# A change to a kernel

A Trainium2 kernel in raw Bass. Each change is traced through the code before it is run; then its result is given, and at the end why.

## The inputs

From the reference program:

~~~python
kernel_name = 'mk_vit_tower_d1_tok_img256_r4_b56edf'
~~~

The reference program's inputs, by name, type and shape:

~~~text
x: float32 [8, 64, 128, 64]
L0_tok_W: float32 [64, 1152]
L0_attn_w_qkv: float32 [64, 1536]
L0_attn_w_out: float32 [512, 64]
L0_attn_b_out: float32 [64]
L0_ffn_router_w1: float32 [64, 32]
L0_ffn_router_b1: float32 [32]
L0_ffn_router_w2: float32 [32, 6]
L0_ffn_router_b2: float32 [6]
L0_ffn_expert_w1: float32 [6, 64, 64]
L0_ffn_expert_b1: float32 [6, 64]
L0_ffn_expert_w2: float32 [6, 64, 64]
L0_ffn_expert_b2: float32 [6, 64]
L0_ffn_expert_w3: float32 [6, 64, 64]
L0_ffn_expert_b3: float32 [6, 64]
~~~

## The kernel

This version passes the check below. Parts that the changes do not touch are left out, as marked.

~~~python
from contextlib import ExitStack
import numpy as np
import concourse.bass as bass
from concourse import mybir
F32 = mybir.dt.float32
F32R = mybir.dt.float32r
ALU = mybir.AluOpType
ACT = mybir.ActivationFunctionType
AX = mybir.AxisListType
B, C, T, V = 8, 64, 128, 64
PATCH, STRIDE = 16, 8
NP = (T + STRIDE - PATCH) // STRIDE + 1
# ... lines 13 to 15 left out
P = 128
NT = TOK // P
CH = 512
NK = CH // P
H = 8
E = 6
PAIRS = E // 2
UNITS = PAIRS * 2
RH = 32
# ... lines 25 to 27 left out
WROWS = 32
# ... lines 29 to 38 left out
def value(n):
    return n.register * n.scale + n.offset if isinstance(n, Count) else n
# ... lines 41 to 64 left out
def build(nc, x, wfold, w_qkv, wqT, w_out, b_out, rw1, rb1, rw2, rb2, w1, b1, w2, b2, w3, b3,
          fold, ident, sel, lower, halves, out):
    with ExitStack() as ctx:
        def sb(name, shape, dt=F32):
            return ctx.enter_context(nc.sbuf_tensor(name, shape, dt))
        def sem(name):
            return ctx.enter_context(nc.semaphore(name))
        bank = [ctx.enter_context(nc.psum_tensor(f"bank{n}", [P, CH], F32)) for n in range(8)]
        hturn_ps, u_ps, y_ps = bank[0], bank[1], bank[2]
        xturn_ps = bank[0:2]
        wturn_ps, tok_ps = bank[3], bank[3]
# ... lines 76 to 83 stand in the diff
        tap = sb("tap", [P, 2, 4, D])
        ident_sb = sb("ident_sb", [P, P])
        wkv = sb("wkv", [P, 2 * H, D])
        wkv_h = sb("wkv_h", [P, 2 * H, D], F32R)
# ... lines 88 to 98 left out
        w2_sb = sb("w2_sb", [P, PAIRS, P])
# ... lines 100 to 110 left out
        rb1_sb = sb("rb1_sb", [RH, 1])
# ... lines 112 to 114 left out
        sel_r = sb("sel_r", [2 * WROWS, PAIRS * P], F32R)
# ... lines 116 to 118 left out
        hT = sb("hT", [P, CH])
# ... lines 120 to 123 left out
        xnT = sb("xnT", [P, 2 * CH], F32R)
# ... lines 125 to 131 left out
        moment = sb("moment", [P, CH])
# ... lines 133 to 135 left out
        h2 = sb("h2", [P, NT, D])
        h2_keep = sb("h2_keep", [P, NT, D])
        f_tok = sb("f_tok", [P, NT, D])
        f_split = sb("f_split", [P, NT, 2 * D], F32R)
        fT = sb("fT", [P, 2 * CH], F32R)
        rhid = sb("rhid", [RH, 2 * CH])
        rt = {n: sb("rt_" + n, [P, NT, E]) for n in ("logit", "shifted", "exp", "prob", "rank",
                                                     "chosen", "shifted2", "exp2", "kept", "weight")}
        rs = {n: sb("rs_" + n, [P, NT]) for n in ("max", "sum", "rsum", "pmax", "sum2", "rsum2")}
        above = sb("above", [P, NT, E, E])
        equal = sb("equal", [P, NT, E, E])
        before = sb("before", [P, NT, E, E])
        outrank = sb("outrank", [P, NT, E, E])
# ... lines 149 to 155 stand in the diff
        lnst = {s: {n: sb(f"ln{s}_{n}", [P, NT] + ([6] if n == "stats" else []))
                    for n in ("stats", "diff", "m2", "diff2", "var", "std", "rstd", "mean")}
                for s in "ab"}
        centred = sb("centred", [P, NT, D])
# ... lines 160 to 174 left out
        tok_done = sem("tok_done")
        hT_ready = sem("hT_ready")
        h_turned = sem("h_turned")
# ... lines 178 to 181 left out
        xn_turned = sem("xn_turned")
        xnT_ready = sem("xnT_ready")
# ... lines 184 to 197 left out
        h2_ready = sem("h2_ready")
        h2_kept = sem("h2_kept")
        lnb = sem("lnb")
        lnb_std = sem("lnb_std")
        f_turned = sem("f_turned")
        fT_ready = sem("fT_ready")
        rh_done = sem("rh_done")
        rh_ready = sem("rh_ready")
        logits_done = sem("logits_done")
        route = sem("route")
        route_exp = sem("route_exp")
# ... lines 209 to 211 left out
        hid1_ready = sem("hid1_ready")
        z2_done = sem("z2_done")
        wb_done = sem("wb_done")
        hid2_ready = sem("hid2_ready")
        hidw_ready = sem("hidw_ready")
        z3_done = sem("z3_done")
        outT_ready = sem("outT_ready")
        out_turned = sem("out_turned")
        out_ready = sem("out_ready")
        out_stored = sem("out_stored")
        LN_VAR = NT + 5
        LN_NORMED = NT + 9
        LN_STEPS = LN_NORMED + 2
        ROUTE_STEPS = 20
        def wait(eng, s, count):
            if isinstance(count, Count) or count > 0:
                eng.wait_ge(s, value(count))
# ... lines 229 to 242 left out
        def _(sp):
            def load_x(b):
                b = value(b)
                for j in range(2):
                    src = x[b, :, :, :].rearrange("c (m q) v -> c m (q v)", q=STRIDE)
# ... lines 248 to 259 left out
            for j in range(2):
                for half in range(2):
                    first = half * STRIDE + 4 * j
# ... lines 263 to 265 left out
            def step(i, do_t, do_a, do_b, do_c, more=True):
# ... lines 267 to 269 left out
                if do_c:
                    sp.wait_ge(out_ready, value(i))
                    for a in range(2):
                        dst = out[value(i - 1)].rearrange("(v c a k) o -> a v c (k o)", c=2, a=2, k=NK)
# ... lines 274 to 285 left out
            sp.wait_ge(out_stored, 2 * 16 * B)
        @block.tensor
        def _(pe):
# ... lines 289 to 293 left out
            for kv in range(2):
                for q in range(4):
                    last = pe.transpose(f_ps[2][:, (kv * 4 + q) * D:(kv * 4 + q + 1) * D],
                                        wkv[0:D, kv * H + 2 * q:kv * H + 2 * q + 2, :],
                                        ident_sb[0:D, 0:D])
            last.then_inc(prep_turned, 1)
            pe.wait_ge(prep_act, 1)
            for h in range(H):
                r = slice(64 * (h % 2), 64 * (h % 2) + 64)
                last = pe.matmul(bank[0][r, (h // 2) * D:(h // 2 + 1) * D], wkvT[r, 0, h // 2, :],
                                 wqT_sb[r, h // 2, :], start=True, stop=True)
            last.then_inc(prep_mul, 1)
            for h in range(H):
                r = slice(64 * (h % 2), 64 * (h % 2) + 64)
                for copy in range(2):
                    col = (h // 2) * D
                    last = pe.matmul(bank[1 + h % 2][64 * copy:64 * copy + 64, col:col + D],
                                     wkvT[r, 1, h // 2, :], wo_sb[r, h // 2, :],
                                     start=True, stop=True)
            last.then_inc(prep_mul, 1)
# ... lines 314 to 316 left out
            def tokens(b, part):
                if part == 0:
                    pe.wait_ge(x_loaded, value(160 * b + 160))
                for n in (2 * part, 2 * part + 1):
                    half, s = n // 4, n % 4
                    for c in range(2):
                        last = pe.matmul(tok_ps[64 * c:64 * c + 64, :], tap[:, half, s, :],
                                         xt[:, 8 * c + half:8 * c + half + 8, s, :],
                                         start=(n == 0), stop=(n == 7))
                if part == 3:
                    last.then_inc(tok_done, 1)
            def scaled_products(b):
                pe.wait_ge(moment_copied, value(b + 1))
                pe.wait_ge(squared, value(2 * NT * b + 2 * NT))
                for h in range(H):
                    last = pe.matmul(u_ps[64 * (h % 2):64 * (h % 2) + 64, (h // 2) * D:(h // 2 + 1) * D],
                                     moment[:, h * D:(h + 1) * D], vo[:, h % 2, h // 2, :],
                                     start=True, stop=True)
                last.then_inc(u_done, 1)
            def gate_matrix(b):
                pe.wait_ge(u_copied, value(b + 1))
                for q in range(4):
                    last = pe.matmul(g_ps[:, 0:D], qkT[:, q].rearrange("p c i -> p (c i)"),
                                     u_sb[:, q, :], start=(q == 0), stop=(q == 3))
                last.then_inc(g_done, 1)
            def attention(b):
                pe.wait_ge(g_split, value(2 * b + 2))
                for n in range(NT):
                    for g in (g_h, g_l):
                        last = pe.matmul(y_ps[:, group(n) * D:(group(n) + 1) * D],
                                         xnT[:, n * P:(n + 1) * P], g[:, :],
                                         start=(g is g_h), stop=(g is g_l))
# ... lines 349 to 354 stand in the diff
                    for k in range(NK):
                        last = pe.transpose(hturn_ps[:, k * P:(k + 1) * P], hT[:, k * P:(k + 1) * P],
                                            ident_sb[:, :])
                    last.then_inc(h_turned, 1)
                def turn_weights():
                    for k in range(NK):
# ... lines 361 to 370 stand in the diff
                        wait(pe, outT_ready, c)
                    else:
                        pe.wait_ge(hid1_ready, value(UNITS * c + u - 2))
                    for w in (w1_h, w1_l):
                        last = pe.matmul(f_ps[u % 3][:, :], w[:, pair * P:(pair + 1) * P],
# ... lines 376 to 395 stand in the diff
                        pe.matmul(z3_ps[:, :], b3_st[:, :], wT[:, :], start=True, stop=False)
                    pe.wait_ge(hidw_ready, value(UNITS * c + 2 * pair + 2))
                    for ch in range(2):
                        pe.matmul(z3_ps[64 * ch:64 * ch + 64, :], w3_sb[:, pair, :],
                                  hidw[(2 * pair + ch) % 4][:, :], start=False,
# ... lines 401 to 408 stand in the diff
                    pe.wait_ge(lnb, value(LN_STEPS * b + LN_STEPS))
                    if do_c:
                        pe.wait_ge(wT_ready, value(c + 1))
                    for ch in range(2):
                        for k in range(NK):
                            last = pe.transpose(fturn_ps[ch][:, k * P:(k + 1) * P],
                                                f_split[:, group(ch * NK + k), :].bitcast(F32),
                                                ident_sb[:, :])
                        last.then_inc(f_turned, 1)
                def router_hidden():
                    pe.wait_ge(fT_ready, value(2 * b + 2))
                    for ch in range(2):
                        for w in (rw1_h, rw1_l):
                            last = pe.matmul(rh_ps[ch][:, :], w[:, :], fT[:, ch * CH:(ch + 1) * CH],
                                             start=(w is rw1_h), stop=(w is rw1_l))
                        last.then_inc(rh_done, 1)
                def logits():
                    pe.wait_ge(rh_ready, value(2 * b + 2))
                    for n in range(NT):
                        last = pe.matmul(logit_ps[:, group(n) * 8:group(n) * 8 + E],
                                         rhid[:, n * P:(n + 1) * P], rw2_sb[:, :], start=True, stop=True)
                    last.then_inc(logits_done, 1)
                def turn_xn():
                    pe.wait_ge(lna, value(LN_STEPS * a + LN_STEPS))
                    if do_b:
                        pe.wait_ge(u_copied, value(b + 1))
                    for ch in range(2):
                        for k in range(NK):
                            last = pe.transpose(xturn_ps[ch][:, k * P:(k + 1) * P],
                                                xn_split[:, group(ch * NK + k), :].bitcast(F32),
                                                ident_sb[:, :])
                        last.then_inc(xn_turned, 1)
                def keys(n):
                    for half in range(2):
                        m = 2 * n + half
                        if m == 0:
                            pe.wait_ge(xnT_ready, value(2 * a + 2))
                        elif m == 2:
                            if do_b:
                                pe.wait_ge(h2_ready, value(b + 1))
                        elif m >= 3:
                            pe.wait_ge(squared, value(2 * NT * a + m - 2))
                        for w in (wkv_h, wkv_l):
                            last = pe.matmul(bank[m % 3][:, :], xnT[:, n * P:(n + 1) * P],
                                             w[:, half * H:(half + 1) * H, :],
                                             start=(w is wkv_h), stop=(w is wkv_l))
                        last.then_inc(kv_done, 1)
                def moments(n, a=a):
                    if n == 0:
                        if do_b:
                            pe.wait_ge(route, value(ROUTE_STEPS * b + 1))
                    pe.wait_ge(scaled_ready, value(NT * a + n + 2))
                    for tile in (n, n + 1):
# ... lines 462 to 467 stand in the diff
                    turn_weights()
                    first(0)
                if do_b:
                    moments(NT - 2, b)
                if do_c:
                    first(1)
                if do_b:
                    scaled_products(b)
                if do_c:
                    first(2)
                if do_b:
                    gate_matrix(b)
                if do_c:
                    first(3)
                    first(4)
                if do_b:
# ... lines 484 to 542 stand in the diff
        @block.scalar
        def _(act):
            for dst, src in (
                (ident_sb[:, :], ident),
# ... lines 547 to 555 left out
                (rb1_sb[:, :], rb1), (rw2_sb[:, :], rw2), (rb2_bc[:, :], rb2.partition_broadcast(P)),
                (sel_sb[:, :], sel), (lower_bc[:, :], lower.partition_broadcast(P)),
                (halves_sb[:, :], halves),
            ):
                act.dma_start(dst, src).then_inc(weights_loaded, 16)
            act.wait_ge(zeroed, 3)
            for q in range(2):
                act.dma_start(w2_sb[64 * q:64 * q + 64, :, 64 * q:64 * q + 64],
                              w2.rearrange("(p q) h f -> q h p f", q=2)[q]).then_inc(patched, 16)
                act.dma_start(rw1_sb[64 * q:64 * q + 64, 0:RH], rw1).then_inc(patched, 16)
# ... lines 566 to 568 left out
            for n in range(2):
                act.wait_ge(taps_mul, n + 1)
                nc.scalar.activation(taps_sb[:, n * CH:(n + 1) * CH], f_ps[n][0:PATCH * CG, :],
                                     ACT.Copy).then_inc(taps_copied, 1)
            act.wait_ge(prep_turned, 1)
            nc.scalar.activation(wkvT[:, :, :, :], f_ps[2][:, :].rearrange(
                "p (a q j) -> p a q j", a=2, q=4), ACT.Copy).then_inc(prep_act, 1)
            act.wait_ge(prep_mul, 2)
            nc.scalar.activation(qkT[:, :, :, :], bank[0][:, 0:4 * D].rearrange("p (q i) -> p q i", q=4)
                                 .unsqueeze(2).broadcast_to([P, 4, 2, D]), ACT.Copy,
                                 scale=1.0 / TOK).then_inc(prep_act, 1)
            for n in range(2):
                nc.scalar.activation(vo[:, n], bank[1 + n][:, 0:4 * D].rearrange(
# ... lines 582 to 587 stand in the diff
                        act.wait_ge(kv_done, value(2 * NT * a + m + 1))
                        if half == 0:
                            wait(act, reduced, NT * a + n - 3)
                        nc.scalar.activation(squares[n % 4][:, half * H:(half + 1) * H, :],
                                             bank[m % 3][:, :].rearrange("p (h d) -> p h d", d=D),
                                             ACT.Square).then_inc(squared, 1)
                def std(n):
# ... lines 595 to 610 stand in the diff
                if do_a:
                    act.wait_ge(h_turned, value(a + 1))
                    wait(act, bias_added, a)
                    wait(act, lna, LN_STEPS * a)
                    nc.scalar.activation(h_tok[:, :, :], hturn_ps[:, :].rearrange("p (g o) -> p g o", o=D),
                                         ACT.Copy).then_inc(h_ready, 1)
                if do_c:
# ... lines 618 to 629 stand in the diff
                    wait(act, g_done, b)
                    nc.scalar.activation(u_sb[:, :, :], u_ps[:, 0:4 * D].rearrange(
                        "p (q o) -> p q o", q=4), ACT.Copy).then_inc(u_copied, 1)
# ... lines 633 to 710 stand in the diff
            nc.gpsimd.memset(w2_sb[:, :, :], 0.0).then_inc(zeroed, 1)
            nc.gpsimd.memset(rw1_sb[:, :], 0.0).then_inc(zeroed, 1)
            nc.gpsimd.memset(b3_sb[:, :], 0.0).then_inc(zeroed, 1)
            pool.wait_ge(weights_loaded, 16 * 17)
            def step(i, do_t, do_a, do_b, do_c):
                a = i + 1
                if do_a:
                    pool.wait_ge(h_ready, value(a + 1))
                    wait(pool, h2_ready, a)
                    nc.gpsimd.tensor_tensor(h_bias[:, :, :], h_tok[:, :, :],
                                            bout_bc[:, :].unsqueeze(1).broadcast_to([P, NT, D]),
                                            ALU.add).then_inc(bias_added, 1)
                    for n in range(NT):
                        pool.wait_ge(rstd_ready, value((NT * a + 2 * (n // 2) + 2)))
                        wait(pool, moment_done, NT * a + n - 3)
# ... lines 726 to 732 left out
        def _(dve):
# ... lines 734 to 738 left out
            vec.tensor_reduce(wmean[:, :], wkv[:, :, :], AX.X, ALU.add, negate=True).then_inc(prep, 1)
            dve.wait_ge(prep, 2)
            vec.scalar_tensor_tensor(wkv[:, :, :], wmean[:, :].unsqueeze(2).broadcast_to([P, 2 * H, D]),
                                     1.0 / D, wkv[:, :, :], ALU.mult, ALU.add).then_inc(prep, 1)
# ... lines 743 to 748 left out
            vec.tensor_copy(sel_r[:, :], sel_sb[:, :]).then_inc(prep, 1)
# ... lines 750 to 760 left out
            for q in range(2):
                r = slice(WROWS * q, WROWS * (q + 1))
                vec.scalar_tensor_tensor(b3_st[r, D * q:D * (q + 1)], b3_l[r, :], halves_sb[r, 1:2],
                                         b3_hm[r, :], ALU.mult, ALU.add).then_inc(prep, 1)
# ... lines 765 to 767 left out
            def norm_stats(src, st, chain, base):
                for g in range(NT):
                    vec.bn_stats(st["stats"][:, g, :], src[:, g, :]).then_inc(chain, 1)
# ... lines 771 to 773 left out
                vec.tensor_tensor(st["m2"][:, :], s[:, :, 2], s[:, :, 5], ALU.add).then_inc(chain, 1)
# ... lines 775 to 778 left out
                vec.tensor_tensor(st["var"][:, :], st["m2"][:, :], st["diff2"][:, :], ALU.add).then_inc(chain, 1)
                dve.wait_ge(chain, value(base + NT + 4))
                vec.tensor_scalar(st["var"][:, :], st["var"][:, :], 1.0 / D, EPS, ALU.mult,
                                  ALU.add).then_inc(chain, 1)
# ... lines 783 to 787 left out
            def norm(dst, split, st, chain, base, std_sem, std_count):
                dve.wait_ge(std_sem, value(std_count))
                vec.reciprocal(st["rstd"][:, :], st["std"][:, :]).then_inc(chain, 1)
                dve.wait_ge(chain, value(base + NT + 8))
                vec.tensor_tensor(dst[:, :, :], centred[:, :, :], bcast_d(st["rstd"][:, :]),
                                  ALU.mult).then_inc(chain, 1)
                dve.wait_ge(chain, value(base + LN_NORMED))
                vec.tensor_copy(split[:, :, 0:D], dst[:, :, :]).then_inc(chain, 1)
# ... lines 796 to 798 left out
            def routing(b, part):
                base = ROUTE_STEPS * b
                done = [(0, 3, 14)[part]]
                def then(ins):
                    ins.then_inc(route, 1)
                    done[0] += 1
                def settle():
                    dve.wait_ge(route, value(base + done[0]))
                if part == 0:
                    dve.wait_ge(logits_done, value(b + 1))
# ... lines 809 to 814 left out
                    then(vec.tensor_tensor(rt["shifted"][:, :, :], rt["logit"][:, :, :], bcast_e(rs["max"][:, :]),
                                           ALU.subtract))
                elif part == 1:
                    dve.wait_ge(route_exp, value(2 * b + 1))
# ... lines 819 to 834 left out
                    then(vec.tensor_tensor(outrank[:, :, :, :], above[:, :, :, :], before[:, :, :, :], ALU.add))
                    settle()
                    then(vec.tensor_reduce(rt["rank"][:, :, :], outrank[:, :, :, :], AX.X, ALU.add))
                    settle()
                    then(vec.tensor_scalar(rt["chosen"][:, :, :], rt["rank"][:, :, :], 1.5, None, ALU.is_lt))
                    then(vec.tensor_tensor(rt["shifted2"][:, :, :], rt["prob"][:, :, :], bcast_e(rs["pmax"][:, :]),
                                           ALU.subtract))
                else:
                    dve.wait_ge(route_exp, value(2 * b + 2))
                    then(vec.tensor_tensor(rt["kept"][:, :, :], rt["exp2"][:, :, :], rt["chosen"][:, :, :],
                                           ALU.mult))
                    settle()
                    then(vec.tensor_reduce(rs["sum2"][:, :], rt["kept"][:, :, :], AX.X, ALU.add))
# ... lines 848 to 850 left out
                    then(vec.tensor_tensor(rt["weight"][:, :, :], rt["kept"][:, :, :], bcast_e(rs["rsum2"][:, :]),
# ... lines 852 to 854 left out
                    twice = rt["weight"][:, :, :].unsqueeze(2).broadcast_to([P, NT, 2, E])
                    then(vec.tensor_copy(parts[:, :, :, 0, :], twice))
                    settle()
                    then(vec.tensor_tensor(parts[:, :, :, 1, :], twice, parts[:, :, :, 0, :].bitcast(F32),
                                           ALU.subtract))
# ... lines 860 to 865 stand in the diff
                                      ALU.add).then_inc(reduced, 1)
                def vars_of(n):
                    dve.wait_ge(reduced, value(NT * a + n + 2))
                    vec.tensor_scalar(variance[:, n:n + 2, :], sumsq[:, n:n + 2, :], 1.0 / D, EPS,
                                      ALU.mult, ALU.add).then_inc(varred, 1)
                    dve.wait_ge(varred, value(NT * a + n + 1))
                    vec.tensor_tensor(varprod[:, n:n + 2, :], variance[:, n:n + 2, 0:H],
                                      variance[:, n:n + 2, H:2 * H], ALU.mult).then_inc(varred, 1)
                def rstd(n):
                    dve.wait_ge(std_ready, value((NT // 2) * a + n // 2 + 1))
                    vec.reciprocal(rstd_kv[:, n:n + 2, :], stdprod[:, n:n + 2, :]).then_inc(rstd_ready, 2)
                def weigh(u):
# ... lines 878 to 885 stand in the diff
                if do_b:
                    dve.wait_ge(g_done, value(b + 1))
                    wait(dve, y_done, b)
                    vec.tensor_copy(g_h[:, :], g_ps[:, 0:D]).then_inc(g_split, 1)
# ... lines 890 to 892 left out
                if do_a:
                    wait(dve, moment_done, NT * a)
                    wait(dve, scaled_ready, NT * a)
                    norm(xn, xn_split, lnst["a"], lna, LN_STEPS * a, lna_std, a + 1)
                if do_b:
                    dve.wait_ge(y_done, value(b + 1))
                    dve.wait_ge(bias_added, value(b + 1))
                    wait(dve, h2_kept, b)
                    vec.tensor_tensor(h2[:, :, :], y_ps[:, :].rearrange("p (g o) -> p g o", o=D),
                                      h_bias[:, :, :], ALU.add).then_inc(h2_ready, 1)
                    dve.wait_ge(h2_ready, value(b + 1))
                    norm_stats(h2, lnst["b"], lnb, LN_STEPS * b)
                if do_c:
                    weigh(0)
                if do_b:
                    wait(dve, f_turned, 2 * b)
# ... lines 909 to 958 stand in the diff
        "w1", "b1", "w2", "b2", "w3", "b3", "fold", "ident", "sel", "lower", "halves")
def kernel(**inputs):
    import concourse.bacc as bacc
# ... lines 962 to 964 left out
    laid = {
# ... lines 966 to 972 left out
        "rb1": g["L0_ffn_router_b1"].reshape(RH, 1),
# ... lines 974 to 993 left out
~~~

## The check

Each version is built for the chip and then run in the instruction-level simulator with its race detector on. The run must end, and the outputs must be finite and agree with the reference within bounds. A version can fail by a data race, a semaphore race, a deadlock, NaN or inf, wrong values, a read of memory that it has not written, or a refusal by the build. The simulator fills memory that was never written with NaN and refuses most reads of bytes that still belong to an earlier tile. The race detector takes semaphore waits and drains, with what follows from them, as order. Queue order serves between TensorE's matmuls and transposes, except in the row-tile case below; on another engine it does not order a compute instruction's write after an earlier compute instruction's read, whatever the distance. It also counts as data races, when nothing orders them, two engines on one PSUM bank and 32-partition quadrant, reads included; two matmuls from different row tiles of one tiling mode into one bank and quadrant; and two Pool instructions in which different Q7 cores both read or both write the same 16 partitions, the cores being counted from each operand's start partition. A wait on an engine's compute instruction covers its earlier compute instructions. Most reads of SBUF or PSUM bytes last written under another tensor's name are refused, padding included.

## Change 1, to the kernel above

~~~diff
--- before.py
+++ after.py
@@ -76,8 +76,13 @@
         g_ps, logit_ps, moment_ps = bank[4], bank[4], bank[4]
         fturn_ps = rh_ps = [bank[4], bank[3]]
         f_ps = bank[5:8]
-        z2_ps, wb_ps, z3_ps = f_ps
-        outturn_ps = wb_ps
+        z3_ps = bank[7]
+        def z2_ps(u, drain):
+            return bank[0] if drain and u % 2 else bank[5]
+        def wb_ps(u, drain):
+            return bank[1] if drain and u % 2 else bank[6]
+        def outturn_ps(drain):
+            return bank[2] if drain else bank[6]
         fold_sb = sb("fold_sb", [FOLD_K, PATCH * CG])
         wfold_sb = sb("wfold_sb", [FOLD_K, 1024])
         taps_sb = sb("taps_sb", [PATCH * CG, 1024])
@@ -149,7 +154,7 @@
         wsplit = sb("wsplit", [P, NT, WROWS], F32R)
         wT = sb("wT", [2 * WROWS, CH], F32R)
         hid1 = [sb(f"hid1_{u}", [P, CH]) for u in range(UNITS)]
-        hid2 = [sb(f"hid2_{n}", [P, CH]) for n in range(2)]
+        hid2 = [sb(f"hid2_{u}", [P, CH]) for u in range(UNITS)]
         hidw = [sb(f"hidw_{n}", [P, CH]) for n in range(4)]
         outT = sb("outT", [P, CH])
         out_sb = sb("out_sb", [P, 2, NK, D])
@@ -349,6 +354,7 @@
                 last.then_inc(y_done, 1)
             def step(i, do_t, do_a, do_b, do_c):
                 t, a, b, c = i + 2, i + 1, i, i - 1
+                drain = not do_t and not do_a
                 def turn_h():
                     pe.wait_ge(hT_ready, value(a + 1))
                     wait(pe, squared, 2 * NT * a)
@@ -361,10 +367,12 @@
                         last = pe.transpose(wturn_ps[0:2 * WROWS, k * P:(k + 1) * P],
                                             wsplit[:, 2 * k:2 * k + 2, :].bitcast(F32), ident_sb[:, :])
                     last.then_inc(w_turned, 1)
-                def first(u):
+                def first(u, c=c):
                     pair, ch = u // 2, u % 2
                     if u == 0:
                         wait(pe, hid2_ready, UNITS * c)
+                    elif u == 1 and drain and c == b:
+                        pe.wait_ge(hidw_ready, UNITS * c)
                     elif u == 1:
                         wait(pe, out_ready, c)
                     elif u == 2:
@@ -376,20 +384,24 @@
                                          fT[:, ch * CH:(ch + 1) * CH],
                                          start=(w is w1_h), stop=(w is w1_l))
                     last.then_inc(z1_done, 1)
-                def second(u):
+                def second(u, c=c):
+                    if u < 2:
+                        pe.wait_ge(hid1_ready, value(UNITS * c + 4))
+                    if drain:
+                        pe.wait_ge(hid2_ready, UNITS * c + max(u - 1, 0))
+                    elif u > 0:
+                        pe.wait_ge(hid2_ready, value(UNITS * c + u))
+                    pe.matmul(z2_ps(u, drain)[:, :], w2_sb[:, u // 2, :], hid1[u][:, :],
+                              start=True, stop=True).then_inc(z2_done, 1)
+                def spread(u):
                     pair, ch = u // 2, u % 2
                     if u == 0:
                         pe.wait_ge(hid1_ready, value(UNITS * c + 5))
-                    else:
-                        pe.wait_ge(hid2_ready, value(UNITS * c + u))
-                    pe.matmul(z2_ps[:, :], w2_sb[:, pair, :], hid1[u][:, :],
-                              start=True, stop=True).then_inc(z2_done, 1)
-                    if u == 0:
                         pe.wait_ge(wT_ready, value(c + 1))
                     else:
-                        pe.wait_ge(hidw_ready, value(UNITS * c + u))
+                        pe.wait_ge(hidw_ready, value(UNITS * c + (u - 1 if drain else u)))
                     r = slice(WROWS * ch, WROWS * ch + 2 * E)
-                    pe.matmul(wb_ps[:, :], sel_r[r, pair * P:(pair + 1) * P], wT[r, :],
+                    pe.matmul(wb_ps(u, drain)[:, :], sel_r[r, pair * P:(pair + 1) * P], wT[r, :],
                               start=True, stop=True).then_inc(wb_done, 1)
                 def third(pair):
                     if pair == 0:
@@ -401,8 +413,11 @@
                                   stop=(pair == PAIRS - 1)).then_inc(z3_done, 1)
                 def turn_out():
                     pe.wait_ge(outT_ready, value(c + 1))
+                    if drain:
+                        pe.wait_ge(h2_ready, B)
+                        pe.wait_ge(out_ready, c)
                     for k in range(NK):
-                        last = pe.transpose(outturn_ps[:, k * P:(k + 1) * P], outT[:, k * P:(k + 1) * P],
+                        last = pe.transpose(outturn_ps(drain)[:, k * P:(k + 1) * P], outT[:, k * P:(k + 1) * P],
                                             ident_sb[:, :])
                     last.then_inc(out_turned, 1)
                 def turn_f():
@@ -462,6 +477,18 @@
                         r = 64 * (tile % 2)
                         pe.matmul(moment_ps[r:r + 64, :], xn[:, group(tile), :], scaled[tile % 4][:, :, :],
                                   start=(n == 0), stop=(n == NT - 2)).then_inc(moment_done, 1)
+                if not do_a and do_t:
+                    for part in range(4):
+                        tokens(t, part)
+                    return
+                if not do_a and not do_b:
+                    turn_weights()
+                    for u in range(UNITS):
+                        spread(u)
+                        if u % 2:
+                            third(u // 2)
+                    turn_out()
+                    return
                 if do_a:
                     turn_h()
                 if do_c:
@@ -484,59 +511,78 @@
                     attention(b)
                 if do_c:
                     first(5)
-                if do_a:
-                    turn_xn()
+                if drain:
+                    for u in range(4):
+                        second(u)
+                        spread(u)
+                    third(0)
+                    turn_f()
+                    second(4)
+                    spread(4)
+                    second(5)
+                    spread(5)
+                    router_hidden()
+                    third(1)
+                    logits()
+                    third(2)
+                    first(0, b)
+                    first(1, b)
+                    turn_out()
+                    for u in range(2, UNITS):
+                        first(u, b)
+                    for u in range(UNITS):
+                        second(u, b)
+                    return
+                turn_xn()
                 if do_c:
                     second(0)
+                    spread(0)
+                keys(0)
+                if do_c:
                     second(1)
-                if do_a:
-                    keys(0)
-                    keys(1)
+                    spread(1)
+                keys(1)
                 if do_c:
                     second(2)
+                    spread(2)
                 if do_b:
                     turn_f()
-                if do_a:
-                    keys(2)
+                keys(2)
                 if do_c:
                     third(0)
                 if do_b:
                     router_hidden()
-                if do_a:
-                    keys(3)
+                keys(3)
                 if do_c:
                     second(3)
+                    spread(3)
                 if do_b:
                     logits()
+                    pe.wait_ge(rh_ready, value(2 * b + 2))
                 if do_t:
-                    if do_b:
-                        pe.wait_ge(rh_ready, value(2 * b + 2))
                     tokens(t, 0)
-                if do_a:
-                    keys(4)
+                keys(4)
                 if do_c:
                     third(1)
                     second(4)
+                    spread(4)
                 if do_t:
                     tokens(t, 1)
-                if do_a:
-                    keys(5)
-                    moments(0)
+                keys(5)
+                moments(0)
                 if do_t:
                     tokens(t, 2)
                 if do_c:
                     second(5)
-                if do_a:
-                    keys(6)
+                    spread(5)
+                keys(6)
                 if do_t:
                     tokens(t, 3)
-                if do_a:
-                    keys(7)
-                    moments(2)
+                keys(7)
                 if do_c:
                     third(2)
-                if do_a:
-                    moments(4)
+                moments(2)
+                moments(4)
                 if do_c:
                     turn_out()
             steps(pe, step)
@@ -582,6 +628,7 @@
                     "p (q o) -> p q o", q=4), ACT.Copy).then_inc(prep_act, 1)
             def step(i, do_t, do_a, do_b, do_c):
                 t, a, b, c = i + 2, i + 1, i, i - 1
+                drain = not do_t and not do_a
                 def square(n):
                     for half in range(2):
                         m = 2 * n + half
@@ -595,16 +642,43 @@
                     act.wait_ge(varred, value(NT * a + n + 2))
                     nc.scalar.activation(stdprod[:, n:n + 2, :], varprod[:, n:n + 2, :],
                                          ACT.Sqrt).then_inc(std_ready, 1)
-                def relu1(u):
+                def relu1(u, c=c):
                     act.wait_ge(z1_done, value(UNITS * c + u + 1))
                     wait(act, z2_done, UNITS * (c - 1) + u + 1)
                     nc.scalar.activation(hid1[u][:, :], f_ps[u % 3][:, :], ACT.Relu,
                                          bias=b1_sb[:, u // 2:u // 2 + 1]).then_inc(hid1_ready, 1)
-                def relu2(u):
+                def relu2(u, c=c):
                     act.wait_ge(z2_done, value(UNITS * c + u + 1))
-                    wait(act, hidw_ready, UNITS * c + u - 1)
-                    nc.scalar.activation(hid2[u % 2][:, :], z2_ps[:, :], ACT.Relu,
+                    wait(act, hidw_ready, UNITS * (c - 1) + u + 1)
+                    nc.scalar.activation(hid2[u][:, :], z2_ps(u, drain)[:, :], ACT.Relu,
                                          bias=b2_sb[:, u // 2:u // 2 + 1]).then_inc(hid2_ready, 1)
+                def keep_h2():
+                    wait(act, out_ready, c)
+                    nc.scalar.activation(h2_keep[:, :, :], h2[:, :, :], ACT.Copy).then_inc(h2_kept, 1)
+                def router_exp(count, dst, src):
+                    act.wait_ge(route, value(ROUTE_STEPS * b + count))
+                    nc.scalar.activation(rt[dst][:, :, :], rt[src][:, :, :], ACT.Exp).then_inc(route_exp, 1)
+                def copy_f():
+                    for ch in range(2):
+                        act.wait_ge(f_turned, value(2 * b + ch + 1))
+                        nc.scalar.activation(fT[:, ch * CH:(ch + 1) * CH], fturn_ps[ch][:, :],
+                                             ACT.Copy).then_inc(fT_ready, 1)
+                def router_relu():
+                    for ch in range(2):
+                        act.wait_ge(rh_done, value(2 * b + ch + 1))
+                        wait(act, logits_done, b)
+                        nc.scalar.activation(rhid[:, ch * CH:(ch + 1) * CH], rh_ps[ch][0:RH, :], ACT.Relu,
+                                             bias=rb1_sb[:, 0:1]).then_inc(rh_ready, 1)
+                def copy_out():
+                    act.wait_ge(z3_done, value(UNITS * c + UNITS))
+                    wait(act, out_turned, c)
+                    nc.scalar.activation(outT[:, :], z3_ps[:, :], ACT.Copy).then_inc(outT_ready, 1)
+                def copy_tokens():
+                    act.wait_ge(tok_done, value(t + 1))
+                    wait(act, h_turned, t)
+                    nc.scalar.activation(hT[:, :].rearrange("p (k a v) -> p a k v", k=NK, a=2),
+                                         tok_ps[:, :].rearrange("p (a k v) -> p a k v", k=NK, a=2),
+                                         ACT.Copy).then_inc(hT_ready, 1)
                 def norm_std(chain, count, st, ready):
                     act.wait_ge(chain, value(count + LN_VAR))
                     nc.scalar.activation(st["std"][:, :], st["var"][:, :], ACT.Sqrt).then_inc(ready, 1)
@@ -618,12 +692,13 @@
                     act.wait_ge(w_turned, value(c + 1))
                     wait(act, z3_done, UNITS * c)
                     nc.scalar.activation(wT[:, :], wturn_ps[0:2 * WROWS, :], ACT.Copy).then_inc(wT_ready, 1)
+                if do_c and do_b:
                     relu1(0)
                 if do_b:
                     act.wait_ge(moment_done, value(NT * b + NT))
                     wait(act, u_done, b)
                     nc.scalar.activation(moment[:, :], moment_ps[:, :], ACT.Copy).then_inc(moment_copied, 1)
-                if do_c:
+                if do_c and do_b:
                     relu1(1)
                 if do_b:
                     act.wait_ge(u_done, value(b + 1))
@@ -633,78 +708,78 @@
                 if do_a:
                     norm_std(lna, LN_STEPS * a, lnst["a"], lna_std)
                 if do_c:
-                    wait(act, out_ready, c)
-                    nc.scalar.activation(h2_keep[:, :, :], h2[:, :, :], ACT.Copy).then_inc(h2_kept, 1)
+                    keep_h2()
+                if do_c and not do_a and not do_b:
+                    copy_out()
+                    return
+                if do_t and not do_a:
+                    copy_tokens()
+                    return
+                if do_c:
                     for u in range(2, 6):
                         relu1(u)
-                if do_a:
-                    for ch in range(2):
-                        act.wait_ge(xn_turned, value(2 * a + ch + 1))
-                        nc.scalar.activation(xnT[:, ch * CH:(ch + 1) * CH], xturn_ps[ch][:, :],
-                                             ACT.Copy).then_inc(xnT_ready, 1)
-                if do_b:
-                    norm_std(lnb, LN_STEPS * b, lnst["b"], lnb_std)
-                if do_c:
+                if drain:
                     relu2(0)
                     relu2(1)
-                if do_a:
-                    square(0)
-                    square(1)
-                if do_c:
+                    norm_std(lnb, LN_STEPS * b, lnst["b"], lnb_std)
                     relu2(2)
-                if do_b:
-                    for ch in range(2):
-                        act.wait_ge(f_turned, value(2 * b + ch + 1))
-                        nc.scalar.activation(fT[:, ch * CH:(ch + 1) * CH], fturn_ps[ch][:, :],
-                                             ACT.Copy).then_inc(fT_ready, 1)
-                if do_a:
-                    square(2)
-                    std(0)
-                if do_b:
-                    for ch in range(2):
-                        act.wait_ge(rh_done, value(2 * b + ch + 1))
-                        wait(act, logits_done, b)
-                        nc.scalar.activation(rhid[:, ch * CH:(ch + 1) * CH], rh_ps[ch][0:RH, :], ACT.Relu,
-                                             bias=rb1_sb[:, 0:1]).then_inc(rh_ready, 1)
-                if do_a:
-                    square(3)
-                if do_c:
                     relu2(3)
-                if do_a:
-                    std(2)
-                if do_b:
-                    act.wait_ge(route, value(ROUTE_STEPS * b + 3))
-                    nc.scalar.activation(rt["exp"][:, :, :], rt["shifted"][:, :, :],
-                                         ACT.Exp).then_inc(route_exp, 1)
-                if do_a:
-                    square(4)
-                if do_b:
-                    act.wait_ge(route, value(ROUTE_STEPS * b + 14))
-                    nc.scalar.activation(rt["exp2"][:, :, :], rt["shifted2"][:, :, :],
-                                         ACT.Exp).then_inc(route_exp, 1)
-                if do_c:
+                    copy_f()
                     relu2(4)
-                if do_a:
-                    square(5)
-                if do_c:
                     relu2(5)
-                if do_a:
-                    square(6)
-                    std(4)
+                    router_relu()
+                    router_exp(3, "exp", "shifted")
+                    copy_out()
+                    for u in range(3):
+                        relu1(u, b)
+                    router_exp(14, "exp2", "shifted2")
+                    for u in range(3, UNITS):
+                        relu1(u, b)
+                    for u in range(UNITS):
+                        relu2(u, b)
+                    return
+                for ch in range(2):
+                    act.wait_ge(xn_turned, value(2 * a + ch + 1))
+                    nc.scalar.activation(xnT[:, ch * CH:(ch + 1) * CH], xturn_ps[ch][:, :],
+                                         ACT.Copy).then_inc(xnT_ready, 1)
+                if do_c:
+                    relu2(0)
+                if do_b:
+                    norm_std(lnb, LN_STEPS * b, lnst["b"], lnb_std)
+                square(0)
+                if do_c:
+                    relu2(1)
+                square(1)
+                if do_c:
+                    relu2(2)
+                if do_b:
+                    copy_f()
+                square(2)
+                std(0)
+                if do_b:
+                    router_relu()
+                square(3)
+                if do_c:
+                    relu2(3)
+                std(2)
+                if do_b:
+                    router_exp(3, "exp", "shifted")
+                square(4)
+                if do_c:
+                    relu2(4)
+                if do_b:
+                    router_exp(14, "exp2", "shifted2")
+                square(5)
+                if do_c:
+                    relu2(5)
+                square(6)
+                std(4)
                 if do_t:
-                    act.wait_ge(tok_done, value(t + 1))
-                    wait(act, h_turned, t)
-                    nc.scalar.activation(hT[:, :].rearrange("p (k a v) -> p a k v", k=NK, a=2),
-                                         tok_ps[:, :].rearrange("p (a k v) -> p a k v", k=NK, a=2),
-                                         ACT.Copy).then_inc(hT_ready, 1)
-                if do_a:
-                    square(7)
-                if do_c:
-                    act.wait_ge(z3_done, value(UNITS * c + UNITS))
-                    wait(act, out_turned, c)
-                    nc.scalar.activation(outT[:, :], z3_ps[:, :], ACT.Copy).then_inc(outT_ready, 1)
-                if do_a:
-                    std(6)
+                    copy_tokens()
+                square(7)
+                if do_c:
+                    copy_out()
+                std(6)
             steps(act, step)
         @block.gpsimd
         def _(pool):
@@ -860,6 +935,7 @@
                     assert done[0] == ROUTE_STEPS
             def step(i, do_t, do_a, do_b, do_c):
                 a, b, c = i + 1, i, i - 1
+                drain = not do_t and not do_a
                 def reduce(n):
                     dve.wait_ge(squared, value(2 * NT * a + 2 * n + 2))
                     vec.tensor_reduce(sumsq[:, n, :], squares[n % 4][:, :, :], AX.X,
@@ -878,8 +954,16 @@
                     dve.wait_ge(hid2_ready, value(UNITS * c + u + 1))
                     dve.wait_ge(wb_done, value(UNITS * c + u + 1))
                     wait(dve, z3_done, UNITS * c + u - 3)
-                    vec.tensor_tensor(hidw[u % 4][:, :], hid2[u % 2][:, :], wb_ps[:, :],
+                    vec.tensor_tensor(hidw[u % 4][:, :], hid2[u][:, :], wb_ps(u, drain)[:, :],
                                       ALU.mult).then_inc(hidw_ready, 1)
+                def output():
+                    dve.wait_ge(out_turned, value(c + 1))
+                    dve.wait_ge(h2_kept, value(c + 1))
+                    wait(dve, out_stored, 32 * c)
+                    vec.tensor_tensor(out_sb[:, :, :, :].rearrange("p c k o -> p k c o"),
+                                      outturn_ps(drain)[:, :].rearrange("p (k c o) -> p k c o", k=NK, c=2),
+                                      h2_keep[:, :, :].rearrange("p (k c) o -> p k c o", c=2),
+                                      ALU.add).then_inc(out_ready, 1)
                 if do_a:
                     dve.wait_ge(h_ready, value(a + 1))
                     norm_stats(h_tok, lnst["a"], lna, LN_STEPS * a)
@@ -909,50 +993,50 @@
                     norm(f_tok, f_split, lnst["b"], lnb, LN_STEPS * b, lnb_std, b + 1)
                 if do_c:
                     weigh(1)
-                if do_a:
-                    reduce(0)
+                if not do_a:
+                    if do_c:
+                        for u in range(2, UNITS):
+                            weigh(u)
+                    if do_b:
+                        routing(b, 0)
+                        routing(b, 1)
+                        output()
+                        routing(b, 2)
+                    elif do_c:
+                        output()
+                    return
+                reduce(0)
                 if do_c:
                     weigh(2)
-                if do_a:
-                    reduce(1)
-                    vars_of(0)
-                    reduce(2)
-                    rstd(0)
-                    reduce(3)
-                    vars_of(2)
+                reduce(1)
+                vars_of(0)
+                reduce(2)
+                rstd(0)
+                reduce(3)
+                vars_of(2)
                 if do_c:
                     weigh(3)
-                if do_a:
-                    rstd(2)
+                rstd(2)
                 if do_b:
                     routing(b, 0)
-                if do_a:
-                    reduce(4)
+                reduce(4)
                 if do_b:
                     routing(b, 1)
                 if do_c:
                     weigh(4)
-                if do_a:
-                    reduce(5)
-                    vars_of(4)
+                reduce(5)
+                vars_of(4)
                 if do_b:
                     routing(b, 2)
                 if do_c:
                     weigh(5)
-                if do_a:
-                    reduce(6)
-                    rstd(4)
-                    reduce(7)
-                    vars_of(6)
-                    rstd(6)
-                if do_c:
-                    dve.wait_ge(out_turned, value(c + 1))
-                    dve.wait_ge(h2_kept, value(c + 1))
-                    wait(dve, out_stored, 32 * c)
-                    vec.tensor_tensor(out_sb[:, :, :, :].rearrange("p c k o -> p k c o"),
-                                      outturn_ps[:, :].rearrange("p (k c o) -> p k c o", k=NK, c=2),
-                                      h2_keep[:, :, :].rearrange("p (k c) o -> p k c o", c=2),
-                                      ALU.add).then_inc(out_ready, 1)
+                reduce(6)
+                rstd(4)
+                reduce(7)
+                vars_of(6)
+                rstd(6)
+                if do_c:
+                    output()
             steps(dve, step)
 PREP_STEPS = 17
 _INS = ("x", "wfold", "w_qkv", "wqT", "w_out", "b_out", "rw1", "rb1", "rw2", "rb2",
~~~

### Trace

1. Hunks in order.
   - Banks: `z3_ps` is bank 7. `z2_ps` is bank 5, or bank 0 for odd u in a drain. `wb_ps` is bank 6, or bank 1. `outturn_ps` is bank 6, or bank 2 in a drain.
   - `hid2` goes from 2 to 6 buffers, adding 8 KiB per partition.
   - PE: `drain` is added. `first` and `second` take `c`. `spread` is split out of `second`. `turn_out` gains waits on `h2_ready` and `out_ready`.
   - PE step: early returns for t-only and c-only, a new drain order, and the steady order interleaved anew.
   - ACT: `relu1` and `relu2` take `c`, helpers are factored out, and there is a drain order.
   - DVE: `weigh` uses `hid2[u]`, `output` is factored out, and when `not do_a` the order is weigh(2..5), routing 0, routing 1, output, routing 2.

2. Steps with B = 8: i = -2 is t only, i = 6 has a=7, b=6, c=5, i = 7 has b=7, c=6 (drain), and i = 8 has c=7 (drain). The body of `steps` is left out; only its calls are used here.

3. Are the bank handovers in i = 7 ordered for c = 6?
   - `second(0)` writes bank 5 after `hid1_ready` >= 40, which is relu1(3), the reader of bank 5.
   - `spread(0)` writes bank 6 after 41, relu1(4).
   - `second(1)` writes bank 0. `scaled_products` already waited `squared` for all of batch 7.
   - `spread(1)` writes bank 1, formerly `u_ps`. `gate_matrix` waited `u_copied` >= 8.
   - `second(2)` waits `hid2_ready` >= 37 and `spread(2)` waits `hidw_ready` >= 37. `second(3)` and `spread(3)` wait 38.
   - Units 4 and 5 go the same way, two behind. These are all ordered.

4. Bank 7 under `third(0)`: relu1(5) reads it, and `third` has no wait of its own there. `second(3)` needs relu2(1), which sits behind relu1(5) on ACT, so the wait covers it.

5. Can i = 7 stall?
   - ACT: relu2(0), relu2(1), norm_std, relu2(2), relu2(3), copy_f.
   - DVE: norm_stats, weigh(0), norm, weigh(1), weigh(2)...
   - PE `spread(2)` needs weigh(0), which needs relu2(0) and wb 0. `spread(3)` needs weigh(1), behind norm, behind norm_std, behind relu2(1), whose z2 is issued already.
   - `turn_f` follows with no later dependence. weigh(4) needs `z3_done` 37, given by third(0).
   - router_exp(3) needs routing 0 after weigh(5), whose inputs `second(5)` and `spread(5)` come before `router_hidden`.
   - copy_out needs third(2), and `turn_out` comes after it. DVE `output` follows routing 1, whose exp is before copy_out on ACT. No cycle is found.

6. The early units of b = 7.
   - `first(0, b)` waits `hid2_ready` >= 42, so relu2(4) is off bank 5.
   - `first(1, b)` waits `hidw_ready` >= 42, so weigh(4) is off bank 6.
   - `first(2, b)` waits `outT_ready` >= 7, so z3 has been read.
   - `first(3, b)` waits `hid1_ready` >= 43.
   - `second(0, b)` waits 46. `second(2, b)` waits `hid2_ready` 43, behind all of relu1 on ACT.
   - relu2(u, b) overwrites `hid2[u]` after `hidw_ready` >= 36+u+1, the previous batch's weigh(u).
   - `turn_out` writes bank 2 after `h2_ready` >= 8, since DVE is then off `y_ps`. All of this closes.

7. Steady state, i = 3.
   - PE: second(0), spread(0), keys(0), second(1), spread(1), keys(1), second(2), spread(2), turn_f, keys(2).
   - ACT: relu2(0), norm_std, square(0), relu2(1), square(1), relu2(2), copy_f.
   - `second(1)` needs relu2(0). `keys(1)` m=3 needs square(0)'s first half, behind norm_std, whose DVE stats precede weigh(0). `second(2)` needs relu2(1), after square(0).
   - Later, `keys(7)` m=15 needs `squared` 13, from square(6). third(2) needs weigh(5), behind routing 2, behind router_exp(14), with every PE input issued earlier. This part runs.

8. Who orders `wsplit` before `turn_weights`? The printed function is only `for k in range(NK):` and `pe.transpose(wturn_ps[...], wsplit[:, 2 * k:2 * k + 2, :].bitcast(F32), ...)`, then `w_turned`. It contains no wait, and none stands at its call. The order must come from some earlier PE wait that follows `routing(b, 2)` on DVE.
   - Steady: third(2) waits `hidw_ready` 6c+6, which is weigh(5), placed after `routing(b, 2)`. That serves.
   - Step 0 has no c. moments(4) waits `scaled_ready` for tile 5, which needs rstd(4), again after routing 2. That serves.
   - i = 6 into i = 7: third(2) again.

9. i = 7 into i = 8. DVE now runs `weigh(2)`..`weigh(5)` first, then `routing(b, 0)`, `routing(b, 1)`, `output()`, `routing(b, 2)`. So third(2)'s wait on `hidw_ready` >= 42 no longer covers routing 2. Remaining PE waits:
   - `first(1, b)`: `hidw_ready` 42, before any routing.
   - `turn_out`: `outT_ready` 7, `h2_ready` 8, `out_ready` 6. The last is the previous output; the one just before routing 2 would be 7.
   - `first(2..5, b)`: `outT_ready` and `hid1_ready`.
   - `second(0..5, b)`: `hid1_ready` 46 and `hid2_ready` up to 46.

10. Do those ACT increments bring routing 2 along? Before relu1(3, b), ACT runs `router_exp(14, "exp2", "shifted2")`, waiting `route` >= 154. Routing 2 makes steps 155 to 160, starting with `kept` from `exp2`. After it ACT waits only `z1_done`, `z2_done` and `hidw_ready` counts of at most 42. None depends on `route` 155 or more.

11. The write side: in part 2, `vec.tensor_copy(parts[:, :, :, 0, :], twice)` and the following subtract fill the split weights. The definition of `parts` is left out, yet `wsplit` is what PE transposes, its F32R split layout fits, and no other printed write fills it. PE in i = 8 begins with `turn_weights()` at once, so its reads of `wsplit` have no ordering against those DVE writes. `spread(0)`'s waits come later and do not help. A late DVE would also give stale weights of batch 6.

12. Rest of i = 8: spread(0) waits `hid1_ready` 47, spread(1) waits `hidw_ready` 42, and third(0)'s bank 7 is covered by `hid2_ready` 46. `turn_out` waits `out_ready` 7. ACT's `wT` write waits `z3_done` 42. These are sound apart from the missing edge. The `hid2` growth cannot be totalled, as other buffers are unseen.

13. Weighing: no stall, illegal operand or bank conflict was found. The one fault is the lost edge from routing part 2 to the last `turn_weights`, caused by hoisting weigh(5) above routing. The race detector does not depend on actual timing, so the forecast is a data race on `wsplit`. Stale finite values would be the second symptom. The residual doubt is an unseen wait in `steps`.

Verdict before the run: it fails with a data race (chance of passing: 6 in 100).

### Result

The version failed with a data race.

~~~text
RaceCondition: Single-core race (core 0)
READ(wsplit) without proper synchronization with prior op WRITE(wsplit) which is DVE instruction #713, but this READ is only synchronized with DVE instructions through #707.
Prior Instruction I-3335 : DVE TensorCopy wait:S[route]>=158 out=[dt.float32r@wsplit_set:[[256, 128], [32, 8], [12, 2], [1, 6]]] in=[dt.float32@rt_weight_set:[[48, 128], [6, 8], [0, 2], [1, 6]]]  update:S[route]++1
Current Instruction I-1339 :  PE Matmult out=[dt.float32@bank3_set:[[512, 64], [1, 128]]] in=[dt.float32@ident_sb_set:[[128, 128], [1, 128]], dt.float32@wsplit_set:[[256, 128], [1, 64]]] start_tensor_calc=True stop_tensor_calc=True is_transpose=True tile_size=(128, 64) tile_position=(0, 0) 
~~~

## Trying a fix

Step 11 found this fault: the DVE copy behind `route` >= 158 writes `wsplit` at increment 159, and the bank 3 transpose reads it. A repair can make PE wait for 160, the closing subtract, before the last `turn_weights()`. Waiting only there keeps the hoisted `weigh` calls.

~~~diff
--- before.py
+++ after.py
@@ -483,4 +483,5 @@
                     return
                 if not do_a and not do_b:
+                    pe.wait_ge(route, value(ROUTE_STEPS * c + ROUTE_STEPS))
                     turn_weights()
                     for u in range(UNITS):
~~~

At c = 7 the wait asks for 160, the last count of `route`, so both writes of `wsplit` precede the transposes. No deadlock is expected: routing 2 needs `router_exp(14, ...)` and the preceding `output()`, whose PE inputs were all issued in i = 7. No buffer or increment is added. The remaining risk is a second fault that this message hid, perhaps in a left-out line; the printed bank and buffer handovers of i = 8 recount as ordered. Chance of passing: 90 in 100.

The patched version passed the check.

The patched version passed, which confirms the missing edge and shows no second fault behind it under the check; it was not run on a chip. The patch cures the fault: 160 is the count of the last write that the transposes read, so no more order is added than the data needs. It gives up no part of the change and no overlap beyond the racing one.

## Why change 1 failed

A read on one engine is ordered behind a compute instruction's write on another by a wait, direct or through other engines, that counts the write's increment or that of a later compute instruction or drain on the writing engine. The message reports a read without that order, and the Trainium skill's page "Trainium Architecture — The Big Picture" says that engines synchronize only through semaphores. Before the change, `routing(b, 2)` stood before `weigh(5)` on DVE, so the `hidw_ready` wait in `third(2)` covered it. In step i = 7 the change runs `weigh(5)` first, and the latest DVE order that still reaches PE is `route` >= 154, through `router_exp(14, ...)` on ACT. This fits the message: `output()` and the `route` steps 155 to 159 are six instructions, #708 to #713 if waits carry no number. A chip could read stale weights of batch 6 or half-written weights of batch 7 (not run).

The trace in hindsight. The forecast was right. Step 9 decided it, by finding that `hidw_ready` >= 42 no longer covers routing 2, and step 10 closed the remaining path through ACT. The list of PE waits in step 9 leaves out the `hid2_ready` >= 42 of `first(0, b)`, which does not bring routing 2 along either. Step 11 took `parts` to be `wsplit` although its definition is left out, and the message's output operand settles that. Step 13 left open a wait in the unseen `steps`, and the message settles that none orders the pair. The `hid2` growth in step 12 was not totalled, but the failing and the patched version both reached the simulator with it.

To carry over. When a reorder moves one producer behind another on an engine, list every consumer that has no wait of its own and relied on a later instruction's semaphore to cover the moved one. Recheck this in the drain steps separately.
